# A change to a kernel

A Trainium2 kernel in raw Bass. Each change is traced through the code before it is run; then its result is given, and at the end why.

## The inputs

The reference program's inputs, by name, type and shape:

~~~text
x: float32 [64, 128, 128]
adj: int32 [64, 128, 128]
nodemask: float32 [64, 128]
L0_gnn_W_fwd: float32 [128, 128]
L0_gnn_W_bwd: float32 [128, 128]
L0_gnn_W_loop: float32 [128, 128]
L0_gnn_Wg_fwd: float32 [128, 128]
L0_gnn_Wg_bwd: float32 [128, 128]
L0_gnn_Wg_loop: float32 [128, 128]
L0_gnn_b_fwd: float32 [39, 128]
L0_gnn_b_bwd: float32 [39, 128]
L0_gnn_b_loop: float32 [1, 128]
L0_gnn_bg_fwd: float32 [39, 128]
L0_gnn_bg_bwd: float32 [39, 128]
L0_gnn_bg_loop: float32 [1, 128]
~~~

## The kernel

This version passes the check below.

~~~python
from contextlib import ExitStack
import numpy as np
import concourse.bass as bass
from concourse import mybir
F32 = mybir.dt.float32
F32R = mybir.dt.float32r
BF16 = mybir.dt.bfloat16
I32 = mybir.dt.int32
U32 = mybir.dt.uint32
ALU = mybir.AluOpType
ACT = mybir.ActivationFunctionType
AX = mybir.AxisListType
B = 64
N = 128
D = 128
R = 39
FIRST_REL = 2
EPS = 1e-5
HALF = 64
GB = 4
GROUPS = B // GB
RING = 4
ROUNDS = GROUPS // RING
WARM_UP = 12
WARM_STEP = 3
ACT_NORM = 3
STORE_LAG = 7
def gnn_resnorm_kernel(nc, x, adj, w_fwd, w_bwd, w_loop, wg_fwd, wg_bwd, wg_loop,
                       b_fwd, b_bwd, b_loop, bg_fwd, bg_bwd, bg_loop, out):
    x_g = x.rearrange("(g b) n d -> g n b d", b=GB)
    adj_g = adj.rearrange("(g b) n m -> g n b m", b=GB)
    out_g = out.rearrange("(g b) n d -> g n b d", b=GB)
    ctx = ExitStack()
    with ctx:
        def sb(name, shape, dt):
            return ctx.enter_context(nc.sbuf_tensor(name, shape, dt))
        def sem(name):
            return ctx.enter_context(nc.semaphore(name))
        def ring_sem(name):
            return [sem(f"{name}{k}") for k in range(RING)]
        ident = sb("ident", [128, 128], F32)
        shares = sb("shares", [128, 128], F32R)
        minus_half = sb("minus_half", [128, GB], F32)
        w_nat = sb("w_nat", [128, 3, D], F32)
        wg_nat = sb("wg_nat", [128, 3, D], F32)
        wgT = sb("wgT", [128, 3, D], F32)
        wcat_hi = sb("wcat_hi", [128, 2, D], F32R)
        wcat_lo = sb("wcat_lo", [128, 2, D], F32R)
        bias_f = sb("bias_f", [128, 2, D], F32)
        bias_rows = sb("bias_rows", [128, 1, 2 * D], F32R)
        warm = sb("warm", [128, 1], F32)
        x_sb = sb("x_sb", [128, RING, GB, D], F32)
        adj_sb = sb("adj_sb", [128, RING, GB, N], I32)
        mask = sb("mask", [128, RING, GB, N], F32)
        xT_hi = sb("xT_hi", [128, RING, GB * N], F32R)
        xT_lo = sb("xT_lo", [128, RING, GB * N], F32R)
        gate = sb("gate", [128, 2, GB, D], F32)
        vals = sb("vals", [128, RING, GB, D], F32)
        y = sb("y", [128, RING, GB, D], F32)
        o_sb = sb("o_sb", [128, RING, GB, D], F32)
        stats = sb("stats", [128, RING, GB, 3], F32)
        var_eps = sb("var_eps", [128, RING, GB], F32)
        neg_mean = sb("neg_mean", [128, RING, GB], F32)
        rstd = sb("rstd", [128, RING, GB], F32)
        shift = sb("shift", [128, RING, GB], F32)
        excess = sb("excess", [128, RING, GB, N], BF16)
        row_excess = sb("row_excess", [128, GROUPS], F32)
        row_max = sb("row_max", [128, 1], F32)
        all_max = sb("all_max", [1, 1], F32)
        general = sb("general", [1, 1], I32)
        wcat = sb("wcat", [128, 2, 3, D], F32)
        rel_b = sb("rel_b", [128, R, 2, D], F32)
        rel_bg = sb("rel_bg", [128, R, 2, D], F32)
        rel_id = sb("rel_id", [128, R], F32)
        gx = sb("gx", [128, D], F32)
        gadj = sb("gadj", [128, N], I32)
        gadj_pair = sb("gadj_pair", [128, 2, N], F32)
        gxT = sb("gxT", [128, N], F32)
        gh = sb("gh", [128, 2, 3, D], F32)
        gh_b = sb("gh_b", [128, 2, D], F32)
        gg_b = sb("gg_b", [128, 2, D], F32)
        ggate = sb("ggate", [128, 2, D], F32)
        gvals = sb("gvals", [128, 2, D], F32)
        gmask = sb("gmask", [128, 2, N], F32)
        gy = sb("gy", [128, D], F32)
        gbn = sb("gbn", [128, 6], F32)
        gmv = sb("gmv", [128, 2], F32)
        gve = sb("gve", [128, 1], F32)
        grstd = sb("grstd", [128, 1], F32)
        go = sb("go", [128, D], F32)
        xT_ps = [ctx.enter_context(nc.psum_tensor(f"xT_ps{i}", [128, 512], F32)) for i in range(2)]
        hg_ps = [ctx.enter_context(nc.psum_tensor(f"hg_ps{i}", [128, GB, 2, D], F32)) for i in range(2)]
        sum_ps = [ctx.enter_context(nc.psum_tensor(f"sum_ps{i}", [128, GB, D], F32)) for i in range(2)]
        weights_in = sem("weights_in")
        bias_in = sem("bias_in")
        ident_cleared = sem("ident_cleared")
        ident_ready = sem("ident_ready")
        const_ready = sem("const_ready")
        wT_done = sem("wT_done")
        wT_copied = sem("wT_copied")
        wprod_done = sem("wprod_done")
        wcat_step = sem("wcat_step")
        bias_step = sem("bias_step")
        x_in = ring_sem("x_in")
        adj_in = ring_sem("adj_in")
        mask_ready = ring_sem("mask_ready")
        adj_tested = ring_sem("adj_tested")
        xT_done = ring_sem("xT_done")
        hi_ready = ring_sem("hi_ready")
        lo_ready = ring_sem("lo_ready")
        hg_done = ring_sem("hg_done")
        gate_ready = ring_sem("gate_ready")
        vals_ready = ring_sem("vals_ready")
        sums_done = ring_sem("sums_done")
        y_ready = ring_sem("y_ready")
        stats_ready = ring_sem("stats_ready")
        rstd_step = sem("rstd_step")
        shift_ready = ring_sem("shift_ready")
        o_ready_act = ring_sem("o_ready_act")
        o_ready_dve = ring_sem("o_ready_dve")
        stored = ring_sem("stored")
        waits_apart = sem("waits_apart")
        row_max_ready = sem("row_max_ready")
        row_max_T = sem("row_max_T")
        all_max_ready = sem("all_max_ready")
        general_ready = sem("general_ready")
        g_weights_in = sem("g_weights_in")
        g_rel_in = sem("g_rel_in")
        g_rel_id = sem("g_rel_id")
        g_wT_done = sem("g_wT_done")
        g_wT_copied = sem("g_wT_copied")
        g_wprod_done = sem("g_wprod_done")
        g_wcat_ready = sem("g_wcat_ready")
        g_in = sem("g_in")
        g_adj_f = sem("g_adj_f")
        g_T_done = sem("g_T_done")
        g_T_ready = sem("g_T_ready")
        g_h_done = sem("g_h_done")
        g_h_copied = sem("g_h_copied")
        g_loop_biased = sem("g_loop_biased")
        g_loop_h_biased = sem("g_loop_h_biased")
        g_loop_gate = sem("g_loop_gate")
        g_loop_vals = sem("g_loop_vals")
        g_loop_sum = sem("g_loop_sum")
        g_biased = sem("g_biased")
        g_h_biased = sem("g_h_biased")
        g_gate = sem("g_gate")
        g_vals = sem("g_vals")
        g_rel_sum = sem("g_rel_sum")
        g_stat = sem("g_stat")
        g_rstd = sem("g_rstd")
        g_o = sem("g_o")
        g_stored = sem("g_stored")
        def run_slots(eng, slot, lag, peeled=1):
            for s in range(peeled * RING):
                slot(s // RING, s % RING)
            with eng.Fori(peeled, ROUNDS) as rnd:
                for k in range(RING):
                    slot(rnd, k)
            for s in range(lag):
                slot(ROUNDS + s // RING, s % RING)
        def at(rnd, k, back):
            q = (k - back) // RING
            if isinstance(rnd, int) and not 0 <= rnd + q < ROUNDS:
                return None
            return (k - back) % RING, (rnd + q if q else rnd)
        def wait(eng, sems, group, unit=1):
            if group is not None:
                k, rnd = group
                eng.wait_ge(sems[k], (rnd + 1) * unit)
        def wait_apart(eng, one, value):
            eng.wait_ge(one, value)
            eng.sem_inc(waits_apart, 1)
        def act_norm(rnd, k):
            return GB // 2 if isinstance(rnd, int) and rnd == ROUNDS and k == RING - 1 else ACT_NORM
        def wait_all_stored(eng):
            for k in range(RING):
                eng.wait_ge(stored[k], 16 * ROUNDS)
        block = ctx.enter_context(nc.Block())
        @block.sync
        def _(sp):
            sp.dma_start(w_nat[:, 0, :], w_loop).then_inc(weights_in, 16)
            sp.dma_start(wg_nat[:, 0, :], wg_loop).then_inc(weights_in, 16)
            def slot(rnd, k):
                here = at(rnd, k, 0)
                if here is not None:
                    group = rnd * RING + k
                    if at(rnd, k, RING) is not None:
                        wait_apart(sp, adj_tested[k], rnd)
                        wait_apart(sp, mask_ready[k], rnd)
                        sp.dma_start(adj_sb[:, k, :, :], adj_g[group]).then_inc(adj_in[k], 16)
                        wait_apart(sp, y_ready[k], rnd)
                    if not (isinstance(rnd, int) and group == 0):
                        sp.dma_start(x_sb[:, k, :, :], x_g[group]).then_inc(x_in[k], 16)
                    if at(rnd, k, RING) is None:
                        sp.dma_start(adj_sb[:, k, :, :], adj_g[group]).then_inc(adj_in[k], 16)
                back = at(rnd, k, STORE_LAG)
                if back is not None:
                    j = back[0]
                    wait_apart(sp, o_ready_act[j], back[1] + 1)
                    wait_apart(sp, o_ready_dve[j], back[1] + 1)
                    sp.dma_start(out_g[back[1] * RING + j], o_sb[:, j, :, :]).then_inc(stored[j], 16)
            run_slots(sp, slot, STORE_LAG, peeled=2)
            wait_all_stored(sp)
            sp.wait_ge(general_ready, 1)
            with sp.If(sp.value_load(general[0:1, 0:1]) != 0):
                for i, w in ((1, w_fwd), (2, w_bwd)):
                    sp.dma_start(w_nat[:, i, :], w).then_inc(g_weights_in, 16)
                for i, w in ((1, wg_fwd), (2, wg_bwd)):
                    sp.dma_start(wg_nat[:, i, :], w).then_inc(g_weights_in, 16)
                for i, (b, bg) in enumerate(((b_fwd, bg_fwd), (b_bwd, bg_bwd))):
                    sp.dma_start(rel_b[:, :, i, :], b.partition_broadcast(128)).then_inc(g_rel_in, 16)
                    sp.dma_start(rel_bg[:, :, i, :], bg.partition_broadcast(128)).then_inc(g_rel_in, 16)
                with sp.Fori(0, B) as b:
                    sp.dma_start(gx[:, :], x[b]).then_inc(g_in, 16)
                    sp.dma_start(gadj[:, :], adj[b]).then_inc(g_in, 16)
                    sp.wait_ge(g_o, b + 1)
                    sp.dma_start(out[b], go[:, :]).then_inc(g_stored, 16)
                    wait_apart(sp, g_stored, 16 * (b + 1))
        @block.gpsimd
        def _(pool):
            pool.memset(ident[:, :], 0.0).then_inc(ident_cleared, 1)
            pool.memset(shares[:, :].bitcast(F32), 1.0 / HALF).then_inc(const_ready, 1)
            pool.memset(minus_half[:, :], -0.5).then_inc(const_ready, 1)
            pool.wait_ge(ident_cleared, 1)
            pool.affine_select(out=ident[:, :], in_=ident[:, :], compare_op=ALU.not_equal, fill=1.0,
                               base=0, pattern=[[-1, 128]], channel_multiplier=1).then_inc(ident_ready, 1)
            pool.wait_ge(const_ready, 2)
            def rstd_of(rnd, k):
                wait_apart(pool, stats_ready[k], rnd + 1)
                pool.tensor_scalar(var_eps[:, k, :], stats[:, k, :, 2], 1.0 / D, EPS, ALU.mult, ALU.add)
                pool.tensor_scalar(neg_mean[:, k, :], stats[:, k, :, 1], -1.0, 0.0, ALU.mult, ALU.add)\
                    .then_inc(rstd_step, 1)
                step = 2 * (rnd * RING + k)
                pool.wait_ge(rstd_step, step + 1)
                pool.tensor_tensor(rstd[:, k, :], var_eps[:, k, :], minus_half[:, :], ALU.pow)\
                    .then_inc(rstd_step, 1)
                pool.wait_ge(rstd_step, step + 2)
                pool.tensor_tensor(shift[:, k, :], neg_mean[:, k, :], rstd[:, k, :], ALU.mult)\
                    .then_inc(shift_ready[k], 1)
            def slot(rnd, k):
                here = at(rnd, k, 0)
                if here is not None:
                    wait(pool, sums_done, at(rnd, k, RING))
                    wait_apart(pool, adj_in[k], 16 * (rnd + 1))
                    pool.tensor_scalar(mask[:, k, :, :], adj_sb[:, k, :, :], 1.0, 0.0, ALU.mult, ALU.add)\
                        .then_inc(mask_ready[k], 1)
                back = at(rnd, k, 3)
                if back is not None:
                    rstd_of(back[1], back[0])
            run_slots(pool, slot, 3)
            wait_all_stored(pool)
            pool.wait_ge(general_ready, 1)
            with pool.If(pool.value_load(general[0:1, 0:1]) != 0):
                pool.iota(rel_id[:, :], pattern=[[1, R]], base=FIRST_REL, channel_multiplier=0,
                          allow_small_or_imprecise_dtypes=True).then_inc(g_rel_id, 1)
                with pool.Fori(0, B) as b:
                    wait_apart(pool, g_in, 32 * (b + 1))
                    pool.tensor_copy(gadj_pair[:, 1, :], gadj[:, :]).then_inc(g_adj_f, 1)
                    wait_apart(pool, g_stat, 3 * b + 3)
                    pool.tensor_scalar(gve[:, :], gmv[:, 1:2], EPS, 1.0, ALU.add, ALU.mult).then_inc(g_rstd, 1)
                    pool.wait_ge(g_rstd, 2 * b + 1)
                    pool.tensor_tensor(grstd[:, :], gve[:, :], minus_half[:, 0:1], ALU.pow).then_inc(g_rstd, 1)
        @block.tensor
        def _(pe):
            def keep_busy(n):
                for _ in range(n):
                    pe.transpose(hg_ps[1][:, 0, 0, :], ident[:, :], ident[:, :])
            def transpose_x(group, k):
                wait(pe, x_in, group, 16)
                for b in range(GB):
                    t = pe.transpose(xT_ps[k % 2][:, b * N:(b + 1) * N], x_sb[:, k, b, :], ident[:, :])
                t.then_inc(xT_done[k], 1)
            pe.wait_ge(ident_ready, 1)
            keep_busy(WARM_UP)
            pe.wait_ge(weights_in, 32)
            pe.transpose(sum_ps[0][:, 0, :], w_nat[:, 0, :], ident[:, :])
            pe.transpose(sum_ps[0][:, 1, :], wg_nat[:, 0, :], ident[:, :]).then_inc(wT_done, 1)
            transpose_x((0, 0), 0)
            pe.wait_ge(wT_copied, 1)
            pe.matmul(sum_ps[1][:, 0, :], w_nat[:, 0, :], wgT[:, 0, :], start=True, stop=True)\
                .then_inc(wprod_done, 1)
            def start_with_bias(k):
                for b in range(0, GB, 2):
                    pe.matmul(hg_ps[k % 2][:, b:b + 2, :, :].rearrange("p b a d -> p b (a d)"), shares[:, :],
                              bias_rows[:, :, :].broadcast_to([128, 2, 2 * D]), start=True, stop=True)
            def project(k, graphs):
                for b in graphs:
                    for xT, w in ((xT_hi, wcat_hi), (xT_hi, wcat_lo), (xT_lo, wcat_hi)):
                        mm = pe.matmul(hg_ps[k % 2][:, b, :, :], xT[:, k, b * N:(b + 1) * N], w[:, :, :],
                                       start=False, stop=True, skip_group_check=True)
                return mm
            def aggregate(group, k):
                wait(pe, mask_ready, group)
                wait(pe, vals_ready, group)
                for b in range(GB):
                    mm = pe.matmul(sum_ps[k % 2][:, b, :], mask[:, k, b, :], vals[:, k, b, :],
                                   start=True, stop=True)
                mm.then_inc(sums_done[k], 1)
            def slot(rnd, k):
                here, projected, summed = at(rnd, k, 0), at(rnd, k, 1), at(rnd, k, 2)
                j = (k - 1) % RING
                early = isinstance(rnd, int) and rnd == 0 and k < 2
                def transpose_here():
                    if here is not None:
                        wait(pe, lo_ready, at(rnd, k, 2))
                        transpose_x(here, k)
                if early and k:
                    transpose_here()
                if projected is not None:
                    if early:
                        pe.wait_ge(bias_step, 2)
                        pe.wait_ge(wcat_step, 4)
                    wait(pe, vals_ready, at(rnd, k, 3))
                    start_with_bias(j)
                    wait(pe, lo_ready, projected)
                    project(j, range(0, 2))
                if not early:
                    transpose_here()
                if projected is not None:
                    project(j, range(2, 3))
                if summed is not None:
                    wait(pe, y_ready, at(rnd, k, 4))
                    aggregate(summed, summed[0])
                if projected is not None:
                    project(j, range(3, 4)).then_inc(hg_done[j], 1)
            run_slots(pe, slot, 2)
            pe.wait_ge(row_max_ready, 1)
            pe.transpose(xT_ps[0][0:1, 0:128], row_max[:, 0:1], ident[:, :]).then_inc(row_max_T, 1)
            wait_all_stored(pe)
            pe.wait_ge(general_ready, 1)
            with pe.If(pe.value_load(general[0:1, 0:1]) != 0):
                pe.wait_ge(g_weights_in, 64)
                for i in range(3):
                    pe.transpose(xT_ps[0][:, i * 128:(i + 1) * 128], w_nat[:, i, :], ident[:, :])
                for i in range(3):
                    t = pe.transpose(xT_ps[1][:, i * 128:(i + 1) * 128], wg_nat[:, i, :], ident[:, :])
                t.then_inc(g_wT_done, 1)
                pe.wait_ge(g_wT_copied, 1)
                for i in range(3):
                    mm = pe.matmul(sum_ps[0][:, i, :], w_nat[:, i, :], wgT[:, i, :], start=True, stop=True)
                mm.then_inc(g_wprod_done, 1)
                pe.wait_ge(g_wcat_ready, 2)
                with pe.Fori(0, B) as b:
                    pe.wait_ge(g_adj_f, b + 1)
                    pe.transpose(xT_ps[0][:, 0:128], gx[:, :], ident[:, :])
                    pe.transpose(xT_ps[0][:, 128:256], gadj_pair[:, 1, :], ident[:, :]).then_inc(g_T_done, 1)
                    pe.wait_ge(g_T_ready, b + 1)
                    for i in range(2):
                        mm = pe.matmul(hg_ps[i][:, 0:2, :, :].rearrange("p b a d -> p (b a d)")[:, 0:3 * D],
                                       gxT[:, :], wcat[:, i, :, :], start=True, stop=True)
                    mm.then_inc(g_h_done, 1)
                    pe.wait_ge(g_loop_vals, b + 1)
                    pe.matmul(sum_ps[0][:, 0, :], gmask[:, 0, :], gvals[:, 0, :], start=True, stop=False,
                              skip_group_check=True).then_inc(g_loop_sum, 1)
                    with pe.Fori(0, R) as r:
                        pe.wait_ge(g_vals, b * R + r + 1)
                        for i in range(2):
                            mm = pe.matmul(sum_ps[0][:, 0, :], gmask[:, i, :], gvals[:, i, :], start=False,
                                           stop=False, skip_group_check=True)
                        mm.then_inc(g_rel_sum, 1)
        @block.scalar
        def _(act):
            act.dma_start(x_sb[:, 0, :, :], x_g[0]).then_inc(x_in[0], 16)
            act.dma_start(bias_f[:, 0, :], b_loop.partition_broadcast(128)).then_inc(bias_in, 16)
            act.dma_start(bias_f[:, 1, :], bg_loop.partition_broadcast(128)).then_inc(bias_in, 16)
            act.wait_ge(ident_ready, 1)
            act.activation(warm[:, :], ident[:, 0:1], ACT.Sigmoid)
            def normalise(group, graphs):
                j = group[0]
                for b in graphs:
                    a = act.activation(o_sb[:, j, b, :], y[:, j, b, :], ACT.Identity,
                                       bias=shift[:, j, b:b + 1], scale=rstd[:, j, b:b + 1])
                return a
            def slot(rnd, k):
                here = at(rnd, k, 0)
                if here is not None:
                    wait(act, xT_done, here)
                    wait(act, hg_done, at(rnd, k, RING))
                    act.activation(xT_hi[:, k, :], xT_ps[k % 2][:, :], ACT.Copy).then_inc(hi_ready[k], 1)
                normalised = at(rnd, k, 4)
                if normalised is not None:
                    wait(act, shift_ready, normalised)
                    wait(act, stored, at(rnd, k, 4 + RING), 16)
                    normalise(normalised, range(act_norm(rnd, k) - 1))
                back = at(rnd, k, 1)
                if back is not None:
                    j = back[0]
                    wait(act, hg_done, back)
                    wait(act, vals_ready, at(rnd, k, 3))
                    act.activation(gate[:, j % 2, :, :], hg_ps[j % 2][:, :, 1, :], ACT.Sigmoid)\
                        .then_inc(gate_ready[j], 1)
                if normalised is not None:
                    last = act_norm(rnd, k) - 1
                    normalise(normalised, range(last, last + 1)).then_inc(o_ready_act[normalised[0]], 1)
                if here is not None:
                    wait(act, adj_in, here, 16)
                    group = rnd * RING + k
                    act.activation(excess[:, k, :, :], adj_sb[:, k, :, :].bitcast(U32), ACT.Relu, bias=-1.0,
                                   accum_out=row_excess[:, bass.ds(group, 1)]).then_inc(adj_tested[k], 1)
            run_slots(act, slot, 4, peeled=2)
            wait_all_stored(act)
            act.wait_ge(general_ready, 1)
            with act.If(act.value_load(general[0:1, 0:1]) != 0):
                with act.Fori(0, B) as b:
                    act.wait_ge(g_loop_biased, b + 1)
                    act.activation(ggate[:, 0, :], gg_b[:, 0, :], ACT.Sigmoid).then_inc(g_loop_gate, 1)
                    with act.Fori(0, R) as r:
                        act.wait_ge(g_biased, b * R + r + 1)
                        act.activation(ggate[:, :, :], gg_b[:, :, :], ACT.Sigmoid).then_inc(g_gate, 1)
        @block.vector
        def _(dve):
            dve.wait_ge(wT_done, 1)
            dve.tensor_copy(wgT[:, 0, :], sum_ps[0][:, 1, :]).then_inc(wT_copied, 1)
            def split_weights(part, ps, step):
                dve.tensor_copy(wcat_hi[:, part, :], ps).then_inc(wcat_step, 1)
                dve.wait_ge(wcat_step, step + 1)
                dve.tensor_tensor(wcat_lo[:, part, :], ps, wcat_hi[:, part, :].bitcast(F32), ALU.subtract)\
                    .then_inc(wcat_step, 1)
            split_weights(0, sum_ps[0][:, 0, :], 0)
            dve.wait_ge(bias_in, 32)
            dve.tensor_copy(bias_rows[:, 0, :], bias_f[:, :, :].rearrange("p a d -> p (a d)"))\
                .then_inc(bias_step, 1)
            dve.wait_ge(bias_step, 1)
            dve.tensor_tensor(bias_rows[HALF:128, 0, :], bias_f[HALF:128, :, :].rearrange("p a d -> p (a d)"),
                              bias_rows[HALF:128, 0, :].bitcast(F32), ALU.subtract).then_inc(bias_step, 1)
            dve.wait_ge(wprod_done, 1)
            split_weights(1, sum_ps[1][:, 0, :], 2)
            def slot(rnd, k):
                here = at(rnd, k, 0)
                if here is not None:
                    wait(dve, hg_done, at(rnd, k, RING))
                    wait(dve, hi_ready, here)
                    dve.tensor_tensor(xT_lo[:, k, :], xT_ps[k % 2][:, :], xT_hi[:, k, :].bitcast(F32), ALU.subtract)\
                        .then_inc(lo_ready[k], 1)
                summed = at(rnd, k, 2)
                if summed is not None:
                    j = summed[0]
                    wait(dve, sums_done, summed)
                    wait(dve, o_ready_act, at(rnd, k, 2 + RING))
                    wait(dve, o_ready_dve, at(rnd, k, 2 + RING))
                    dve.scalar_tensor_tensor(out=y[:, j, :, :], in0=sum_ps[j % 2][:, :, :], scalar=0.0,
                                             in1=x_sb[:, j, :, :], op0=ALU.max, op1=ALU.add)\
                        .then_inc(y_ready[j], 1)
                back = at(rnd, k, 1)
                if back is not None:
                    j = back[0]
                    wait(dve, gate_ready, back)
                    wait(dve, sums_done, at(rnd, k, 1 + RING))
                    dve.tensor_tensor(vals[:, j, :, :], hg_ps[j % 2][:, :, 0, :], gate[:, j % 2, :, :], ALU.mult)\
                        .then_inc(vals_ready[j], 1)
                if summed is not None:
                    j = summed[0]
                    wait(dve, y_ready, summed)
                    for b in range(0, GB, 2):
                        st = dve.bn_stats(stats[:, j, b:b + 2, :].rearrange("p b s -> p (b s)"),
                                          y[:, j, b:b + 2, :].rearrange("p b d -> p d b"))
                    st.then_inc(stats_ready[j], 1)
                back = at(rnd, k, 4)
                if back is not None:
                    j = back[0]
                    wait_apart(dve, shift_ready[j], back[1] + 1)
                    if at(rnd, k, 4 + RING) is not None:
                        wait_apart(dve, stored[j], 16 * back[1])
                    for b in range(act_norm(rnd, k), GB):
                        ts = dve.tensor_scalar(o_sb[:, j, b, :], y[:, j, b, :], rstd[:, j, b:b + 1],
                                               shift[:, j, b:b + 1], ALU.mult, ALU.add)
                    ts.then_inc(o_ready_dve[j], 1)
            run_slots(dve, slot, 4, peeled=2)
            wait(dve, adj_tested, (RING - 1, ROUNDS - 1))
            dve.tensor_reduce(row_max[:, :], row_excess[:, :], AX.X, ALU.max).then_inc(row_max_ready, 1)
            dve.wait_ge(row_max_T, 1)
            dve.tensor_reduce(all_max[:, :], xT_ps[0][0:1, 0:128], AX.X, ALU.max).then_inc(all_max_ready, 1)
            dve.wait_ge(all_max_ready, 1)
            dve.tensor_scalar(general[:, :], all_max[:, :], 0.0, None, ALU.is_gt).then_inc(general_ready, 1)
            wait_all_stored(dve)
            dve.wait_ge(general_ready, 1)
            with dve.If(dve.value_load(general[0:1, 0:1]) != 0):
                dve.wait_ge(g_wT_done, 1)
                dve.tensor_copy(wgT[:, :, :], xT_ps[1][:, 0:3 * D].rearrange("p (a d) -> p a d", a=3))\
                    .then_inc(g_wT_copied, 1)
                dve.tensor_copy(wcat[:, 0, :, :], xT_ps[0][:, 0:3 * D].rearrange("p (a d) -> p a d", a=3))\
                    .then_inc(g_wcat_ready, 1)
                dve.wait_ge(g_wprod_done, 1)
                dve.tensor_copy(wcat[:, 1, :, :], sum_ps[0][:, 0:3, :]).then_inc(g_wcat_ready, 1)
                dve.wait_ge(g_rel_in, 64)
                dve.wait_ge(g_rel_id, 1)
                with dve.Fori(0, B) as b:
                    dve.wait_ge(g_T_done, b + 1)
                    dve.tensor_copy(gxT[:, :], xT_ps[0][:, 0:128])
                    dve.tensor_copy(gadj_pair[:, 0, :], xT_ps[0][:, 128:256]).then_inc(g_T_ready, 1)
                    dve.wait_ge(g_h_done, b + 1)
                    for i in range(2):
                        cp = dve.tensor_copy(gh[:, i, :, :], hg_ps[i][:, 0:2, :, :]
                                             .rearrange("p b a d -> p (b a) d")[:, 0:3, :])
                    cp.then_inc(g_h_copied, 1)
                    dve.wait_ge(g_h_copied, b + 1)
                    dve.tensor_tensor(gg_b[:, 0, :], gh[:, 1, 0, :], bias_f[:, 1, :], ALU.add)\
                        .then_inc(g_loop_biased, 1)
                    dve.tensor_tensor(gh_b[:, 0, :], gh[:, 0, 0, :], bias_f[:, 0, :], ALU.add)\
                        .then_inc(g_loop_h_biased, 1)
                    dve.tensor_scalar(gmask[:, 0, :], gadj_pair[:, 1, :], 1.0, None, ALU.is_equal)
                    dve.wait_ge(g_loop_gate, b + 1)
                    dve.wait_ge(g_loop_h_biased, b + 1)
                    dve.tensor_tensor(gvals[:, 0, :], gh_b[:, 0, :], ggate[:, 0, :], ALU.mult)\
                        .then_inc(g_loop_vals, 1)
                    dve.wait_ge(g_T_ready, b + 1)
                    wait_apart(dve, g_loop_sum, b + 1)
                    with dve.Fori(0, R) as r:
                        dve.tensor_tensor(gg_b[:, :, :], gh[:, 1, 1:3, :], rel_bg[:, r, :, :], ALU.add)\
                            .then_inc(g_biased, 1)
                        dve.tensor_tensor(gh_b[:, :, :], gh[:, 0, 1:3, :], rel_b[:, r, :, :], ALU.add)\
                            .then_inc(g_h_biased, 1)
                        dve.tensor_scalar(gmask[:, :, :], gadj_pair[:, :, :], rel_id[:, bass.ds(r, 1)], None,
                                          ALU.is_equal)
                        dve.wait_ge(g_gate, b * R + r + 1)
                        dve.wait_ge(g_h_biased, b * R + r + 1)
                        dve.tensor_tensor(gvals[:, :, :], gh_b[:, :, :], ggate[:, :, :], ALU.mult)\
                            .then_inc(g_vals, 1)
                        dve.wait_ge(g_rel_sum, b * R + r + 1)
                    dve.scalar_tensor_tensor(out=gy[:, :], in0=sum_ps[0][:, 0, :], scalar=0.0, in1=gx[:, :],
                                             op0=ALU.max, op1=ALU.add).then_inc(g_stat, 1)
                    dve.wait_ge(g_stat, 3 * b + 1)
                    dve.bn_stats(gbn[:, :], gy[:, :]).then_inc(g_stat, 1)
                    wait_apart(dve, g_stat, 3 * b + 2)
                    dve.bn_aggr(gmv[:, :], gbn[:, :]).then_inc(g_stat, 1)
                    dve.wait_ge(g_rstd, 2 * b + 2)
                    dve.tensor_scalar(go[:, :], gy[:, :], gmv[:, 0:1], grstd[:, 0:1], ALU.subtract, ALU.mult)\
                        .then_inc(g_o, 1)
_INS = ["x", "adj"] + [f"L0_gnn_{p}_{d}" for p in ("W", "Wg", "b", "bg") for d in ("fwd", "bwd", "loop")]
def kernel(**inputs):
    import concourse.bacc as bacc
    from concourse.bass_utils import run_bass_kernel_spmd
    nc = bacc.Bacc("TRN2", target_bir_lowering=False, num_devices=1)
    arrays, args = {}, []
    for name in _INS:
        a = np.ascontiguousarray(inputs[name])
        arrays[f"in_{name}"] = a
        args.append(nc.dram_tensor(f"in_{name}", a.shape, mybir.dt.from_np(a.dtype), kind="ExternalInput").ap())
    out = nc.dram_tensor("out", (B, N, D), F32, kind="ExternalOutput").ap()
    gnn_resnorm_kernel(nc, *args, out)
    result = run_bass_kernel_spmd(nc, [arrays], core_ids=[0])
    return result.results[0]["out"]
~~~

## The check

Each version is built for the chip and then run in the instruction-level simulator with its race detector on. The run must end, and the outputs must be finite and agree with the reference within bounds. A version can fail by a data race, a semaphore race, a deadlock, NaN or inf, wrong values, a read of memory that it has not written, or a refusal by the build. The simulator fills memory that was never written with NaN and refuses most reads of bytes that still belong to an earlier tile. The race detector takes semaphore waits and drains, with what follows from them, as order. Queue order serves between TensorE's matmuls and transposes, except in the row-tile case below; on another engine it does not order a compute instruction's write after an earlier compute instruction's read, whatever the distance. It also counts as data races, when nothing orders them, two engines on one PSUM bank and 32-partition quadrant, reads included; two matmuls from different row tiles of one tiling mode into one bank and quadrant; and two Pool instructions in which different Q7 cores both read or both write the same 16 partitions, the cores being counted from each operand's start partition. A wait on an engine's compute instruction covers its earlier compute instructions. Most reads of SBUF or PSUM bytes last written under another tensor's name are refused, padding included.

## Change 1, to the kernel above

~~~diff
--- before.py
+++ after.py
@@ -24,6 +24,7 @@
 WARM_UP = 12
 WARM_STEP = 3
 ACT_NORM = 3
+ACT_NORM_LAST = 2
 STORE_LAG = 7
 def gnn_resnorm_kernel(nc, x, adj, w_fwd, w_bwd, w_loop, wg_fwd, wg_bwd, wg_loop,
                        b_fwd, b_bwd, b_loop, bg_fwd, bg_bwd, bg_loop, out):
@@ -119,6 +120,10 @@
         o_ready_act = ring_sem("o_ready_act")
         o_ready_dve = ring_sem("o_ready_dve")
         stored = ring_sem("stored")
+        half_projected = sem("half_projected")
+        half_gated = sem("half_gated")
+        half_valued = sem("half_valued")
+        half_summed = sem("half_summed")
         waits_apart = sem("waits_apart")
         row_max_ready = sem("row_max_ready")
         row_max_T = sem("row_max_T")
@@ -171,8 +176,20 @@
         def wait_apart(eng, one, value):
             eng.wait_ge(one, value)
             eng.sem_inc(waits_apart, 1)
-        def act_norm(rnd, k):
-            return GB // 2 if isinstance(rnd, int) and rnd == ROUNDS and k == RING - 1 else ACT_NORM
+        def parts(group):
+            last = isinstance(group[1], int) and group == (RING - 1, ROUNDS - 1)
+            return (range(0, GB // 2), range(GB // 2, GB)) if last else (range(GB),)
+        def span(graphs):
+            return slice(graphs[0], graphs[-1] + 1)
+        def wait_part(eng, sems, half, group, graphs):
+            if graphs[-1] < GB - 1:
+                eng.wait_ge(half, 1)
+            else:
+                wait(eng, sems, group)
+        def part_sem(sems, half, group, graphs):
+            return half if graphs[-1] < GB - 1 else sems[group[0]]
+        def act_norm(group):
+            return ACT_NORM_LAST if len(parts(group)) > 1 else ACT_NORM
         def wait_all_stored(eng):
             for k in range(RING):
                 eng.wait_ge(stored[k], 16 * ROUNDS)
@@ -284,23 +301,33 @@
                 for b in range(0, GB, 2):
                     pe.matmul(hg_ps[k % 2][:, b:b + 2, :, :].rearrange("p b a d -> p b (a d)"), shares[:, :],
                               bias_rows[:, :, :].broadcast_to([128, 2, 2 * D]), start=True, stop=True)
+            def project_hi(k, graphs):
+                for b in graphs:
+                    for w in (wcat_hi, wcat_lo):
+                        pe.matmul(hg_ps[k % 2][:, b, :, :], xT_hi[:, k, b * N:(b + 1) * N], w[:, :, :],
+                                  start=False, stop=True, skip_group_check=True)
+            def project_lo(k, graphs):
+                for b in graphs:
+                    mm = pe.matmul(hg_ps[k % 2][:, b, :, :], xT_lo[:, k, b * N:(b + 1) * N], wcat_hi[:, :, :],
+                                   start=False, stop=True, skip_group_check=True)
+                return mm
             def project(k, graphs):
-                for b in graphs:
-                    for xT, w in ((xT_hi, wcat_hi), (xT_hi, wcat_lo), (xT_lo, wcat_hi)):
-                        mm = pe.matmul(hg_ps[k % 2][:, b, :, :], xT[:, k, b * N:(b + 1) * N], w[:, :, :],
-                                       start=False, stop=True, skip_group_check=True)
-                return mm
-            def aggregate(group, k):
+                project_hi(k, graphs)
+                return project_lo(k, graphs)
+            def aggregate(group):
+                k = group[0]
                 wait(pe, mask_ready, group)
-                wait(pe, vals_ready, group)
-                for b in range(GB):
-                    mm = pe.matmul(sum_ps[k % 2][:, b, :], mask[:, k, b, :], vals[:, k, b, :],
-                                   start=True, stop=True)
-                mm.then_inc(sums_done[k], 1)
+                for graphs in parts(group):
+                    wait_part(pe, vals_ready, half_valued, group, graphs)
+                    for b in graphs:
+                        mm = pe.matmul(sum_ps[k % 2][:, b, :], mask[:, k, b, :], vals[:, k, b, :],
+                                       start=True, stop=True)
+                    mm.then_inc(part_sem(sums_done, half_summed, group, graphs), 1)
             def slot(rnd, k):
                 here, projected, summed = at(rnd, k, 0), at(rnd, k, 1), at(rnd, k, 2)
                 j = (k - 1) % RING
                 early = isinstance(rnd, int) and rnd == 0 and k < 2
+                last = projected is not None and len(parts(projected)) > 1
                 def transpose_here():
                     if here is not None:
                         wait(pe, lo_ready, at(rnd, k, 2))
@@ -310,19 +337,25 @@
                 if projected is not None:
                     if early:
                         pe.wait_ge(bias_step, 2)
-                        pe.wait_ge(wcat_step, 4)
                     wait(pe, vals_ready, at(rnd, k, 3))
                     start_with_bias(j)
+                    if early:
+                        pe.wait_ge(wcat_step, 4)
+                    wait(pe, hi_ready, projected)
+                    project_hi(j, range(0, 2))
                     wait(pe, lo_ready, projected)
-                    project(j, range(0, 2))
+                    mm = project_lo(j, range(0, 2))
+                    if last:
+                        mm.then_inc(half_projected, 1)
+                        project(j, range(2, 4)).then_inc(hg_done[j], 1)
                 if not early:
                     transpose_here()
-                if projected is not None:
+                if projected is not None and not last:
                     project(j, range(2, 3))
                 if summed is not None:
                     wait(pe, y_ready, at(rnd, k, 4))
-                    aggregate(summed, summed[0])
-                if projected is not None:
+                    aggregate(summed)
+                if projected is not None and not last:
                     project(j, range(3, 4)).then_inc(hg_done[j], 1)
             run_slots(pe, slot, 2)
             pe.wait_ge(row_max_ready, 1)
@@ -366,39 +399,47 @@
             act.dma_start(bias_f[:, 1, :], bg_loop.partition_broadcast(128)).then_inc(bias_in, 16)
             act.wait_ge(ident_ready, 1)
             act.activation(warm[:, :], ident[:, 0:1], ACT.Sigmoid)
+            def copy_hi(group):
+                k, rnd = group
+                wait(act, xT_done, group)
+                wait(act, hg_done, at(rnd, k, RING))
+                act.activation(xT_hi[:, k, :], xT_ps[k % 2][:, :], ACT.Copy).then_inc(hi_ready[k], 1)
+            def make_gate(group):
+                k, rnd = group
+                wait(act, vals_ready, at(rnd, k, 2))
+                for graphs in parts(group):
+                    wait_part(act, hg_done, half_projected, group, graphs)
+                    act.activation(gate[:, k % 2, span(graphs), :], hg_ps[k % 2][:, span(graphs), 1, :],
+                                   ACT.Sigmoid).then_inc(part_sem(gate_ready, half_gated, group, graphs), 1)
             def normalise(group, graphs):
-                j = group[0]
+                k, rnd = group
+                if graphs[0] == 0:
+                    wait(act, shift_ready, group)
+                    wait(act, stored, at(rnd, k, RING), 16)
                 for b in graphs:
-                    a = act.activation(o_sb[:, j, b, :], y[:, j, b, :], ACT.Identity,
-                                       bias=shift[:, j, b:b + 1], scale=rstd[:, j, b:b + 1])
-                return a
+                    a = act.activation(o_sb[:, k, b, :], y[:, k, b, :], ACT.Identity,
+                                       bias=shift[:, k, b:b + 1], scale=rstd[:, k, b:b + 1])
+                if graphs[-1] == act_norm(group) - 1:
+                    a.then_inc(o_ready_act[k], 1)
+            def test(group):
+                k, rnd = group
+                wait(act, adj_in, group, 16)
+                act.activation(excess[:, k, :, :], adj_sb[:, k, :, :].bitcast(U32), ACT.Relu, bias=-1.0,
+                               accum_out=row_excess[:, bass.ds(rnd * RING + k, 1)]).then_inc(adj_tested[k], 1)
             def slot(rnd, k):
-                here = at(rnd, k, 0)
-                if here is not None:
-                    wait(act, xT_done, here)
-                    wait(act, hg_done, at(rnd, k, RING))
-                    act.activation(xT_hi[:, k, :], xT_ps[k % 2][:, :], ACT.Copy).then_inc(hi_ready[k], 1)
-                normalised = at(rnd, k, 4)
+                here, gated, normalised = at(rnd, k, 0), at(rnd, k, 1), at(rnd, k, 4)
+                copy_hi(here)
                 if normalised is not None:
-                    wait(act, shift_ready, normalised)
-                    wait(act, stored, at(rnd, k, 4 + RING), 16)
-                    normalise(normalised, range(act_norm(rnd, k) - 1))
-                back = at(rnd, k, 1)
-                if back is not None:
-                    j = back[0]
-                    wait(act, hg_done, back)
-                    wait(act, vals_ready, at(rnd, k, 3))
-                    act.activation(gate[:, j % 2, :, :], hg_ps[j % 2][:, :, 1, :], ACT.Sigmoid)\
-                        .then_inc(gate_ready[j], 1)
+                    normalise(normalised, range(0, ACT_NORM - 1))
+                if gated is not None:
+                    make_gate(gated)
                 if normalised is not None:
-                    last = act_norm(rnd, k) - 1
-                    normalise(normalised, range(last, last + 1)).then_inc(o_ready_act[normalised[0]], 1)
-                if here is not None:
-                    wait(act, adj_in, here, 16)
-                    group = rnd * RING + k
-                    act.activation(excess[:, k, :, :], adj_sb[:, k, :, :].bitcast(U32), ACT.Relu, bias=-1.0,
-                                   accum_out=row_excess[:, bass.ds(group, 1)]).then_inc(adj_tested[k], 1)
-            run_slots(act, slot, 4, peeled=2)
+                    normalise(normalised, range(ACT_NORM - 1, ACT_NORM))
+                test(here)
+            run_slots(act, slot, 0, peeled=2)
+            make_gate((RING - 1, ROUNDS - 1))
+            for k in range(RING):
+                normalise((k, ROUNDS - 1), range(0, act_norm((k, ROUNDS - 1))))
             wait_all_stored(act)
             act.wait_ge(general_ready, 1)
             with act.If(act.value_load(general[0:1, 0:1]) != 0):
@@ -426,47 +467,66 @@
                               bias_rows[HALF:128, 0, :].bitcast(F32), ALU.subtract).then_inc(bias_step, 1)
             dve.wait_ge(wprod_done, 1)
             split_weights(1, sum_ps[1][:, 0, :], 2)
+            def copy_lo(group):
+                k, rnd = group
+                wait(dve, hg_done, at(rnd, k, RING))
+                wait(dve, hi_ready, group)
+                dve.tensor_tensor(xT_lo[:, k, :], xT_ps[k % 2][:, :], xT_hi[:, k, :].bitcast(F32), ALU.subtract)\
+                    .then_inc(lo_ready[k], 1)
+            def make_vals(group):
+                k, rnd = group
+                wait(dve, sums_done, at(rnd, k, RING))
+                for graphs in parts(group):
+                    wait_part(dve, gate_ready, half_gated, group, graphs)
+                    dve.tensor_tensor(vals[:, k, span(graphs), :], hg_ps[k % 2][:, span(graphs), 0, :],
+                                      gate[:, k % 2, span(graphs), :], ALU.mult)\
+                        .then_inc(part_sem(vals_ready, half_valued, group, graphs), 1)
+            def make_y(group, graphs):
+                k, rnd = group
+                wait(dve, o_ready_act, at(rnd, k, RING))
+                wait(dve, o_ready_dve, at(rnd, k, RING))
+                wait_part(dve, sums_done, half_summed, group, graphs)
+                stt = dve.scalar_tensor_tensor(out=y[:, k, span(graphs), :], in0=sum_ps[k % 2][:, span(graphs), :],
+                                               scalar=0.0, in1=x_sb[:, k, span(graphs), :], op0=ALU.max, op1=ALU.add)
+                if graphs[-1] == GB - 1:
+                    stt.then_inc(y_ready[k], 1)
+            def measure(group):
+                k = group[0]
+                wait(dve, y_ready, group)
+                for b in range(0, GB, 2):
+                    st = dve.bn_stats(stats[:, k, b:b + 2, :].rearrange("p b s -> p (b s)"),
+                                      y[:, k, b:b + 2, :].rearrange("p b d -> p d b"))
+                st.then_inc(stats_ready[k], 1)
+            def normalise(group):
+                k, rnd = group
+                wait_apart(dve, shift_ready[k], rnd + 1)
+                if at(rnd, k, RING) is not None:
+                    wait_apart(dve, stored[k], 16 * rnd)
+                for b in range(act_norm(group), GB):
+                    ts = dve.tensor_scalar(o_sb[:, k, b, :], y[:, k, b, :], rstd[:, k, b:b + 1],
+                                           shift[:, k, b:b + 1], ALU.mult, ALU.add)
+                ts.then_inc(o_ready_dve[k], 1)
             def slot(rnd, k):
-                here = at(rnd, k, 0)
-                if here is not None:
-                    wait(dve, hg_done, at(rnd, k, RING))
-                    wait(dve, hi_ready, here)
-                    dve.tensor_tensor(xT_lo[:, k, :], xT_ps[k % 2][:, :], xT_hi[:, k, :].bitcast(F32), ALU.subtract)\
-                        .then_inc(lo_ready[k], 1)
-                summed = at(rnd, k, 2)
+                gated, summed, normalised = at(rnd, k, 1), at(rnd, k, 2), at(rnd, k, 4)
+                copy_lo(at(rnd, k, 0))
                 if summed is not None:
-                    j = summed[0]
-                    wait(dve, sums_done, summed)
-                    wait(dve, o_ready_act, at(rnd, k, 2 + RING))
-                    wait(dve, o_ready_dve, at(rnd, k, 2 + RING))
-                    dve.scalar_tensor_tensor(out=y[:, j, :, :], in0=sum_ps[j % 2][:, :, :], scalar=0.0,
-                                             in1=x_sb[:, j, :, :], op0=ALU.max, op1=ALU.add)\
-                        .then_inc(y_ready[j], 1)
-                back = at(rnd, k, 1)
-                if back is not None:
-                    j = back[0]
-                    wait(dve, gate_ready, back)
-                    wait(dve, sums_done, at(rnd, k, 1 + RING))
-                    dve.tensor_tensor(vals[:, j, :, :], hg_ps[j % 2][:, :, 0, :], gate[:, j % 2, :, :], ALU.mult)\
-                        .then_inc(vals_ready[j], 1)
+                    make_y(summed, range(GB))
+                if gated is not None:
+                    make_vals(gated)
                 if summed is not None:
-                    j = summed[0]
-                    wait(dve, y_ready, summed)
-                    for b in range(0, GB, 2):
-                        st = dve.bn_stats(stats[:, j, b:b + 2, :].rearrange("p b s -> p (b s)"),
-                                          y[:, j, b:b + 2, :].rearrange("p b d -> p d b"))
-                    st.then_inc(stats_ready[j], 1)
-                back = at(rnd, k, 4)
-                if back is not None:
-                    j = back[0]
-                    wait_apart(dve, shift_ready[j], back[1] + 1)
-                    if at(rnd, k, 4 + RING) is not None:
-                        wait_apart(dve, stored[j], 16 * back[1])
-                    for b in range(act_norm(rnd, k), GB):
-                        ts = dve.tensor_scalar(o_sb[:, j, b, :], y[:, j, b, :], rstd[:, j, b:b + 1],
-                                               shift[:, j, b:b + 1], ALU.mult, ALU.add)
-                    ts.then_inc(o_ready_dve[j], 1)
-            run_slots(dve, slot, 4, peeled=2)
+                    measure(summed)
+                if normalised is not None:
+                    normalise(normalised)
+            run_slots(dve, slot, 0, peeled=2)
+            before, last = (RING - 2, ROUNDS - 1), (RING - 1, ROUNDS - 1)
+            make_vals(last)
+            make_y(before, range(GB))
+            make_y(last, parts(last)[0])
+            measure(before)
+            make_y(last, parts(last)[1])
+            measure(last)
+            for k in range(RING):
+                normalise((k, ROUNDS - 1))
             wait(dve, adj_tested, (RING - 1, ROUNDS - 1))
             dve.tensor_reduce(row_max[:, :], row_excess[:, :], AX.X, ALU.max).then_inc(row_max_ready, 1)
             dve.wait_ge(row_max_T, 1)
~~~

### Trace

1. The diff, hunk by hunk.
- Constant `ACT_NORM_LAST = 2`; four semaphores `half_projected`, `half_gated`, `half_valued`, `half_summed`.
- Helpers `parts`, `span`, `wait_part`, `part_sem`; `act_norm` now takes a group. Group (3,3), number 15, is split into graphs 0-1 and 2-3.
- PE: `project` splits into `project_hi` and `project_lo`; `aggregate` runs per part into `sum_ps[k % 2]`; the `wcat_step` wait moves behind `start_with_bias`; a `hi_ready` wait is added; `last` reorders the projection into `hg_ps[1]`.
- ACT: the slot is cut into functions, lag 4 becomes 0, and a tail runs `make_gate` of group 15 and four `normalise` calls.
- DVE: the same, with a tail of `make_vals(last)`, `make_y`, `measure`, `normalise`; these touch `hg_ps`, `sum_ps`, `vals`, `y`, `stats`, `o_sb`.

2. Where is the split seen? `parts` needs `isinstance(group[1], int)`. On PE, `run_slots(pe, slot, 2)` ends with `slot(4, 0)` and `slot(4, 1)`. In `slot(4, 0)`, `at(4,0,1)` gives q = -1 and group (3,3) with an int round, so `last` is true; `summed` is (2,3). In `slot(4, 1)`, `at(4,1,2)` is (3,3), so `aggregate` splits. ACT and DVE name (3,3) as ints in their tails. Inside `Fori` the round is a register and no group splits; on PE, ACT and DVE group 15 appears there only as `here`, in `copy_hi`, `copy_lo`, `test` and the transpose. All three engines agree on the split, and each half semaphore gets one increment.

3. Coverage. In ACT's loop the last slot is group 15: gated up to 14, normalised up to 11. The tail adds gate 15 and normalises 12 to 15. In DVE's loop vals reach 14, y and stats reach 13, normalise reaches 11. The tail adds vals 15, y and stats 14 and 15, normalise 12 to 15. For group 15 ACT takes `range(0, 2)` and increments since `graphs[-1] == act_norm(group) - 1`; DVE takes `range(2, 4)`. In the loop, `range(0, 2)` waits because `graphs[0] == 0` and `range(2, 3)` increments. Every ring semaphore still ends at 4, `stored` at 64.

4. Rewritten wait indices. `make_gate` uses `at(rnd, k, 2)` from the gated group, equal to the old `at(rnd, k, 3)` from the slot. `make_vals`, `make_y` and `normalise` use `at(rnd, k, RING)` from their own group, equal to the old `1 + RING`, `2 + RING`, `4 + RING`. With `peeled=2` the loop rounds are 2 and 3. The lowest case is `normalise` at round 2, group round 1, previous round 0, waiting `stored` for 16. No index falls below zero in the loop.

5. Is `project_hi` safe before `lo_ready`? It reads `xT_hi[:, j]`, written by ACT and covered by `wait(pe, hi_ready, projected)`, and `wcat_hi`, `wcat_lo`, covered by `wcat_step >= 4` in slot (0,1) just ahead of it. `start_with_bias` reads `shares` and `bias_rows`. `bias_rows` is covered by `bias_step >= 2`. `shares` is written by a Pool memset ahead of the `affine_select` that raises `ident_ready`, and a wait on an engine's compute instruction covers its earlier compute instructions. The write into `hg_ps[j % 2]` follows `vals_ready` of the group two earlier. `project_lo` stays behind `lo_ready`. With `range(0, 2)` the order hi, hi, lo, lo changes only the order of addition, all with `start=False` after the bias matmul of that bank. This closes.

6. Banks of `hg_ps[1]` for group 15. The shape `[128, 4, 2, 128]` fp32 is 4096 bytes a partition, two banks; one graph is 1024 bytes, so graphs 0-1 fill one bank and 2-3 the other. After `half_projected`, ACT reads `hg_ps[1][:, 0:2, 1, :]` in the first bank while PE projects 2-3 into the second. DVE reads the first bank after `half_gated`, which ACT's read of that bank raises, while ACT's second activation reads the second bank after `hg_done[3] >= 4`. DVE's second product waits `gate_ready[3] >= 4`. No bank is shared by two engines here.

7. Banks of `sum_ps[1]` for group 15. The shape `[128, GB, D]` fp32 is 4 × 128 × 4 = 2048 bytes, exactly one bank. PE in `slot(4, 1)` waits `y_ready` of group 13, `mask_ready`, `half_valued`, then writes `sum_ps[1][:, 0, :]` and `[:, 1, :]` and raises `half_summed`. It next waits `vals_ready[3] >= 4` and writes `sum_ps[1][:, 2, :]` and `[:, 3, :]`, all 128 partitions. DVE runs `make_y(last, parts(last)[0])`, which waits `o_ready_act[3] >= 3`, `o_ready_dve[3] >= 3`, `half_summed >= 1`, and reads `sum_ps[1][:, 0:2, :]`.

8. Does anything order that read against PE's writes of graphs 2 and 3?
- PE writes before DVE reads: DVE would need `sums_done[3] >= 4` or something after it. `make_y(before, ...)` waits `sums_done[2] >= 4`, raised in `slot(4, 0)`, earlier. `half_summed` sits on the matmul of graph 1. The `o_ready` waits belong to group 11. `sums_done[3] >= 4` is waited only in the second `make_y(last, ...)`, after the read.
- DVE reads before PE writes: PE's only wait before graph 2 is `vals_ready[3] >= 4`, raised inside `make_vals(last)`, which precedes the read in DVE's stream. The first-half `stt` carries no increment, because `graphs[-1]` is 1.
The two accesses are unordered, with bytes 0-1023 read and 1024-2047 written in one bank, on all four quadrants. The Trainium skill, PSUM — Partial Sum Buffer, states that a TensorE write and a VectorE read on one bank and quadrant collide even at disjoint columns, and the check counts such a pair as a data race. Since `vals_ready[3]` is normally up by then, PE continues straight into graph 2 just as `half_summed` releases DVE.

9. Is a deadlock met earlier? DVE's `make_vals(last)` now precedes y of group 14. It needs `half_gated`, which needs `vals_ready` of 13 and `half_projected`; PE needs `vals_ready` of 13, `hi_ready` and `lo_ready` of 15, all raised in the loops. `hg_done[3]` now rises before `aggregate` of 14, which waits `y_ready` of 12 and `vals_ready` of 14, both from the loop. ACT's tail `normalise` of 12 waits `stored[0] >= 48`; SP stores group 8 in its slot 15, needing normalise 8 from slot 12. Group 15 needs store 11, in SP's lag slots, needing only normalise 11. Pool's `rstd_of` for 14 and 15 waits on `stats_ready`, raised before DVE's tail `normalise` calls. No cycle forms.

10. Same-engine neighbours in the DVE tail. `measure(last)` waits `y_ready[3] >= 4`, on the second-half `stt`, which covers the first half. The writes of `y[:, 3]` follow both `o_ready` waits for group 11 and its `bn_stats`, which `o_ready_dve` covers. `vals[:, 3]` is rewritten behind `sums_done[3] >= 3`. Slices from `span` are static, operands keep one PSUM input each, and no memory is added.

11. Weighing. Counts, coverage and the `hg_ps` split hold, and no build refusal or deadlock shows. The one fault is the unordered pair on the single bank of `sum_ps[1]`: DVE's read of graphs 0-1 against PE's matmuls for graphs 2-3 of group 15. No semaphore orders it on any schedule, so the race detector should report it near the end of the main path.

Verdict before the run: it fails with a data race (chance of passing: 4 in 100).

### Result

The version failed with a data race.

~~~text
PsumBankConflict: PSUM bank conflict (core 0): DVE READ(sum_ps1) and the earlier PE WRITE(sum_ps1) both use PSUM bank 7, partitions 0-31, and nothing orders them: the earlier instruction is PE instruction #367 and engine DVE is only synchronized with PE instructions through #365.
Prior Instruction I-739 :  PE Matmult out=[dt.float32@sum_ps1_set+384:[[512, 128], [1, 128]]] in=[dt.float32@vals_set+1920:[[2048, 128], [1, 128]], dt.float32@mask_set+1920:[[2048, 128], [1, 128]]] start_tensor_calc=True stop_tensor_calc=True tile_size=(128, 128) tile_position=(0, 0)  update:S[sums_done3]++1
Current Instruction I-1221 : DVE TensorScalarPtr wait:S[half_summed]>=1 out=[dt.float32@y_set+1536:[[2048, 128], [1, 256]]] in=[dt.float32@sum_ps1_set:[[512, 128], [1, 256]], 0, dt.float32@x_sb_set+1536:[[2048, 128], [1, 256]]] op0=AluOpType.max reverse0=False op1=AluOpType.add reverse1=False apply_transpose=False is_tensor_scalar_addr=False is_scalar_tensor_tensor=True is_tensor_tensor_scan=False negate_second_output=False 
~~~

## Trying a fix

Step 8 of the trace found this fault. PE #367 is graph 3's matmul at `sum_ps1_set+384`, raising `sums_done3`; I-1221 is the first-half `y`, released by `half_summed`, which covers PE only through #365. Both use bank 7. The second half needs another free bank.

~~~diff
--- before.py
+++ after.py
@@ -189,4 +189,9 @@
         def part_sem(sems, half, group, graphs):
             return half if graphs[-1] < GB - 1 else sems[group[0]]
+        def sums_bank(group, graphs):
+            i = group[0] % 2
+            if len(parts(group)) > 1 and graphs[0] >= GB // 2:
+                return xT_ps[i][:, :].rearrange("p (b d) -> p b d", b=GB)
+            return sum_ps[i][:, :, :]
         def act_norm(group):
             return ACT_NORM_LAST if len(parts(group)) > 1 else ACT_NORM
@@ -321,5 +326,5 @@
                     wait_part(pe, vals_ready, half_valued, group, graphs)
                     for b in graphs:
-                        mm = pe.matmul(sum_ps[k % 2][:, b, :], mask[:, k, b, :], vals[:, k, b, :],
+                        mm = pe.matmul(sums_bank(group, graphs)[:, b, :], mask[:, k, b, :], vals[:, k, b, :],
                                        start=True, stop=True)
                     mm.then_inc(part_sem(sums_done, half_summed, group, graphs), 1)
@@ -487,5 +492,6 @@
                 wait(dve, o_ready_dve, at(rnd, k, RING))
                 wait_part(dve, sums_done, half_summed, group, graphs)
-                stt = dve.scalar_tensor_tensor(out=y[:, k, span(graphs), :], in0=sum_ps[k % 2][:, span(graphs), :],
+                stt = dve.scalar_tensor_tensor(out=y[:, k, span(graphs), :],
+                                               in0=sums_bank(group, graphs)[:, span(graphs), :],
                                                scalar=0.0, in1=x_sb[:, k, span(graphs), :], op0=ALU.max, op1=ALU.add)
                 if graphs[-1] == GB - 1:
~~~

Graphs 2 and 3 of group 15 now go to `xT_ps[1]`. Its last readers are `copy_hi` and `copy_lo` of group 15, and PE has waited `hi_ready[3]` and `lo_ready[3]` at 4 in `slot(4, 0)`. DVE reads it only behind `sums_done[3]`, and later users follow DVE's tail. No PSUM space or wait is added, so no deadlock arises. The remaining risks are the slicing of the rearranged view and a later fault that this one hid; both look small. Chance of passing: 89 in 100.

The patched version passed the check.

The run confirms that group 15's second-half sums in `xT_ps[1]` leave no race, deadlock or wrong value that the check reports; the patched version was not run on a chip. The patch cures the fault without an added wait. It keeps the change's half-by-half overlap and uses a bank that is otherwise idle at that point. Another bank was not the only cure: a wait for `sums_done[3]` at 4 before the first-half read would order the pair too, but it would take back that overlap.

## Why change 1 failed

The deciding rule comes from the check and the Trainium skill, PSUM — Partial Sum Buffer: two engines must not use one bank and quadrant unordered, even at disjoint columns. In the original kernel `wait(dve, sums_done, summed)` covered all four matmuls before DVE read the bank.

By that page a chip would be harmed when the accesses overlap: error status 1004 and mostly wrong reads (not run).

The trace in hindsight. Steps 7 and 8 decided it. One clause of step 5 is false, without effect on the verdict: the order hi, hi, lo, lo does not change the order of addition, since each graph's columns still receive `xT_hi` with `wcat_hi`, `xT_hi` with `wcat_lo` and `xT_lo` with `wcat_hi` in that order; only the interleaving of graphs 0 and 1 changes. One clause of step 3 is also false, again without effect: of the ring semaphores, `x_in` and `adj_in` end at 64 as `stored` does, since each of their increments is 16, and the others end at 4. The patched version alters only where the second-half sums are written and read, so its pass bears out, for the simulator, the `hg_ps` split of step 6, the absence of deadlock in step 9 and the DVE tail of step 10.

To carry over. When a PSUM tensor is split into halves so that a reader can start while TensorE still writes, compute the bytes a partition of each half and check that the halves lie in different 2 KiB banks or quadrants; disjoint columns of one bank and quadrant still need an order between the engines' accesses.
